# A change to a kernel

A Trainium2 kernel in raw Bass. Each change is traced through the code before it is run; then its result is given, and at the end why.

## The inputs

From the reference program:

~~~python
kernel_name = 'mk_metaformer_d1_conv_nhwc128_115a66'
~~~

The reference program's inputs, by name, type and shape:

~~~text
x: float32 [1, 256, 256, 128]
L0_conv_mask: float32 [1, 256, 256]
L0_conv_gamma: float32 [128]
L0_conv_beta: float32 [128]
L0_conv_Wq: float32 [128, 256]
L0_conv_Wk: float32 [128, 256]
L0_conv_Wv: float32 [128, 256]
L0_conv_Wb: float32 [128, 4]
L0_conv_Wu: float32 [128, 256]
L0_conv_bu: float32 [256]
L0_conv_Wo: float32 [256, 128]
L0_conv_bo: float32 [128]
L0_ffn_router_w: float32 [128, 8]
L0_ffn_router_b: float32 [8]
L0_ffn_expert_w: float32 [8, 128, 128]
L0_ffn_expert_b: float32 [8, 128]
~~~

## The kernel

This version passes the check below. Parts that the changes do not touch are left out, as marked.

~~~python
from contextlib import ExitStack
import concourse.bass as bass
from concourse import mybir
ALU = mybir.AluOpType
ACT = mybir.ActivationFunctionType
F32 = mybir.dt.float32
F32R = mybir.dt.float32r
U32 = mybir.dt.uint32
def metaformer_kernel(nc, x, mask, gamma, beta, Wq, Wk, Wv, Wb, Wu, bu, Wo, bo,
                      router_w, router_b, expert_w, expert_b, eye, iota8, out):
    _, ROWS, L, D = x.shape
    HC = Wq.shape[1]
    H = Wb.shape[1]
    C = HC // H
    E = router_w.shape[1]
    P = 128
    T = L // P
    BLK = HC // P
    PAIRS = ROWS // 2
    SCALE = float(C) ** -0.5
    EPS_X, EPS_LN, EPS_T = 1e-6, 1e-5, 1e-5
    EXC = 3
# ... lines 23 to 26 left out
    with ExitStack() as ctx:
        def sb(name, shape, dt=F32):
            return ctx.enter_context(nc.sbuf_tensor(name, shape, dt))
        def sem(name):
            return ctx.enter_context(nc.semaphore(name))
        def sems(name, n):
            return [sem(f"{name}{k}") for k in range(n)]
        S = [ctx.enter_context(nc.psum_tensor(f"scores{h}", [P, 512], F32)) for h in range(H)]
        G = [ctx.enter_context(nc.psum_tensor(f"general{k}", [P, 512], F32)) for k in range(3)]
        O = ctx.enter_context(nc.psum_tensor("attended", [P, 512], F32))
        ident = sb("ident", [P, P])
        iota = sb("iota", [P, E])
        gam = sb("gam", [P, 1])
        bet = sb("bet", [P, 1])
        bu_half = sb("bu_half", [P, BLK])
        bo_rows = sb("bo_rows", [P, D])
        rb_rows = sb("rb_rows", [P, E])
        eb = sb("eb", [E, D])
# ... lines 45 to 48 left out
        wq = [sb("wq_hi", [P, HC], F32R), sb("wq_lo", [P, HC], F32R)]
        wk = [sb("wk_hi", [P, HC], F32R), sb("wk_lo", [P, HC], F32R)]
        wv = [sb("wv_hi", [P, HC], F32R), sb("wv_lo", [P, HC], F32R)]
        wu = [sb("wu_hi", [P, HC], F32R), sb("wu_lo", [P, HC], F32R)]
        EW = E * D + E
# ... lines 54 to 73 left out
        xt_f = sb("xt_f", [P, L])
        xt = [sb("xt_hi", [P, L], F32R), sb("xt_lo", [P, L], F32R)]
        q2 = [sb("q_hi", [P, BLK * L], F32R), sb("q_lo", [P, BLK * L], F32R)]
        k2 = [sb("k_hi", [P, BLK * L], F32R), sb("k_lo", [P, BLK * L], F32R)]
        v_s = sb("v_s", [P, T, HC])
        th_u = sb("th_u", [P, 2, BLK * L])
        prob = sb("prob", [P, H, T, L])
        neg_max = sb("neg_max", [P, H, T])
        sums = sb("sums", [P, H, T])
        rsum = sb("rsum", [P, H, T])
        pT = sb("pT", [P, H, T * L])
        on = sb("on", [P, T, HC])
        gated = sb("gated", [P, BLK * L])
        x1 = sb("x1", [P, T, D])
        bn2 = sb("bn2", [P, T, 6])
# ... lines 89 to 93 left out
        lg = sb("lg", [P, T, E])
# ... lines 95 to 102 left out
        wt = sb("wt", [P, T, E])
        wT = sb("wT", [E, L])
        Y = sb("Y", [P, T, E * D])
        x1w = sb("x1w", [P, T, D])
# ... lines 107 to 134 left out
        sc_ready = sems("sc_ready", 2)
# ... lines 136 to 138 left out
        q_ready = sem("q_ready")
        k_ready = sem("k_ready")
        u_ready = sem("u_ready")
        v_ready = sem("v_ready")
        tt_ready = sem("tt_ready")
        pv_ready = sem("pv_ready")
        ec_ready = sems("ec_ready", T)
        ea_ready = sems("ea_ready", T)
        eb_ready = sems("eb_ready", T)
        wT_ready = sem("wT_ready")
        wb_ready = sem("wb_ready")
        ot_ready = sem("ot_ready")
        exp_s = sems("exp_s", H)
        xtf_s = sem("xtf_s")
        pT_s = sems("pT_s", H)
        qhi_s = sem("qhi_s")
# ... lines 155 to 157 left out
        wT_s = sem("wT_s")
        thu_s = sem("thu_s")
        v_s_s = sem("v_s_s")
        lgt_s = sems("lgt_s", 2 * H)
        x1_s = sem("x1_s")
        bn2_s = sem("bn2_s")
        mv2_s = sem("mv2_s")
        ve2_s = sem("ve2_s")
        xthi_s = sem("xthi_s")
        tn_s = sem("tn_s")
        qlo_s = sem("qlo_s")
        klo_s = sem("klo_s")
        ttlo_s = sem("ttlo_s")
        rsum_s = sem("rsum_s")
        lg_s = sem("lg_s")
        top_s = sem("top_s")
        topi_s = sem("topi_s")
# ... lines 175 to 177 left out
        oh_s = sem("oh_s")
        ohw_s = sem("ohw_s")
        wt_s = sem("wt_s")
        on_s = sem("on_s")
        yc_s = sems("yc_s", T)
        ya_s = sems("ya_s", T)
        yb_s = sems("yb_s", T)
        x1w_s = sem("x1w_s")
        gated_s = sem("gated_s")
# ... lines 187 to 192 left out
        xtlo_s = sem("xtlo_s")
# ... lines 194 to 196 left out
        out_s = sem("out_s")
        def at(j, off):
            return 2 * j + off
        def till(eng, s, n):
            if isinstance(n, int) and n <= 0:
                return
            eng.wait_ge(s, n)
        def till_alone(eng, s, n):
            till(eng, s, n)
            eng.nop(nofuse=True)
        def one(ap, r):
            return ap[r] if isinstance(r, int) else ap[bass.ds(r, 1)].squeeze(0)
        def drive1(eng, step):
            for m in range(4):
                step(0, m, m)
            with eng.Fori(1, PAIRS // 4) as j:
                for off in range(4):
                    step(j, off, None)
            for m in range(PAIRS, PAIRS + 3):
                step(PAIRS // 4, m - PAIRS, m)
        def stages1(m):
            return [m is None or 0 <= m - k < PAIRS for k in range(4)]
        def drive2(eng, step):
            for i in range(-1, 2):
                step(i // 2, i % 2, i)
            with eng.Fori(1, ROWS // 2 - 1) as j:
                step(j, 0, None)
                step(j, 1, None)
            for i in range(ROWS - 2, ROWS + 2):
                step(i // 2, i % 2, i)
        def stages2(i):
            return [i is None or 0 <= i + 1 - k < ROWS for k in range(4)]
        block = ctx.enter_context(nc.Block())
        @block.sync
        def _(sp):
            for k, w in enumerate((Wq, Wk, Wv, Wu)):
                sp.dma_start(stage_w[:, 0, k * HC:(k + 1) * HC], w).then_inc(w_in, 16)
            sp.dma_start(stage_w[:, 1, :].rearrange("p (e c) -> p e c", e=E),
                         expert_w.rearrange("e d c -> d e c")).then_inc(w_in, 16)
            for dst, src in ((ident[:], eye), (iota[:], iota8),
                             (gam[:], gamma.rearrange("(d a) -> d a", a=1)),
                             (bet[:], beta.rearrange("(d a) -> d a", a=1)),
                             (bo_rows[:], bo.partition_broadcast(P)),
                             (rb_rows[:], router_b.partition_broadcast(P)),
                             (eb[:], expert_b), (wb[:], Wb),
                             (wo[:], Wo.rearrange("(b p) d -> p b d", p=P))):
                sp.dma_start(dst, src).then_inc(small_in, 16)
            with nc.allow_non_contiguous_dma(reason="256 biases"):
                sp.dma_start(bu_half[:], bu.rearrange("(b p) -> p b", p=P)).then_inc(small_in, 16)
            sp.dma_start(mask_q[:], mask.rearrange("a (p t) v -> p (a t) v", t=T)).then_inc(mask_in, 16)
            def step1(j, off, m):
                if not stages1(m)[0]:
                    return
                till(sp, xn1_pool, 4 * j + off - 3)
                till(sp, xn1_act, 4 * j + off - 3)
                sp.dma_start(x1p[:, off], one(x_pair, 4 * j + off)).then_inc(pair_in[off], 16)
                if m == 3:
                    sp.wait_ge(staged, 1)
                    sp.dma_start(stage_w[:, 0, 0:E], router_w).then_inc(w_in, 16)
            drive1(sp, step1)
            for r in range(2):
                sp.dma_start(xin[:, r], x_row[r]).then_inc(x_in[r], 16)
            def step2(j, off, i):
                _, b, _, d = stages2(i)
                if b and (i is None or i + 2 < ROWS):
                    till(sp, xb_s, at(j, off) + 1)
                    sp.dma_start(xin[:, off], one(x_row, at(j, off) + 2)).then_inc(x_in[off], 16)
                if d:
                    till(sp, out_s, at(j, off) - 1)
                    sp.dma_start(one(out_row, at(j, off) - 2), outb[:, off]).then_inc(stored[off], 16)
            drive2(sp, step2)
            for k in range(2):
                sp.wait_ge(stored[k], 16 * ROWS // 2)
        @block.tensor
        def _(pe):
            def transpose(dst, src):
                return nc.tensor.transpose(dst, src, ident[:])
# ... lines 274 to 307 left out
            def split_product(dst, left, right, lo_left=None, lo_right=None):
                nc.tensor.matmul(dst, left[0], right[0], start=True, stop=False)
                if lo_left:
                    pe.wait_ge(*lo_left)
                nc.tensor.matmul(dst, left[1], right[0], start=False, stop=False)
                if lo_right:
                    pe.wait_ge(*lo_right)
                return nc.tensor.matmul(dst, left[0], right[1], start=False, stop=True)
            def step2(j, off, i):
# ... lines 317 to 319 left out
                def scores(pair):
                    if pair == 0:
                        till(pe, qhi_s, nb)
                        till(pe, khi_s, nb)
                        till(pe, qlo_s, nb)
                        till(pe, klo_s, nb)
                    till(pe, ya_s[pair], nb - 2)
                    till(pe, yb_s[pair], nb - 2)
                    if pair == 0:
                        till(pe, pT_s[H - 1], nb - 1)
                    for a in range(T):
                        for kp, qp in ((0, 0), (1, 0), (0, 1)):
                            for e in range(2):
                                rows = slice(e * C, (e + 1) * C)
                                mm = nc.tensor.matmul(
                                    S[2 * pair + e][:, a * L:(a + 1) * L],
                                    k2[kp][rows, pair * L + a * P:pair * L + (a + 1) * P],
                                    q2[qp][rows, pair * L:(pair + 1) * L],
                                    start=(kp, qp) == (0, 0), stop=(kp, qp) == (0, 1))
                    mm.then_inc(sc_ready[pair], 1)
                def probs_transposed(h):
                    till(pe, exp_s[h], nb)
                    for a in range(T):
                        for t in range(T):
                            mm = transpose(S[h][:, t * L + a * P:t * L + (a + 1) * P],
                                           prob[:, h, a, t * P:(t + 1) * P])
                    mm.then_inc(pt_ready[h], 1)
                def attend(h):
                    till(pe, pT_s[h], nb)
                    for a in range(T):
                        for t in range(T):
                            mm = nc.tensor.matmul(O[:, a * HC + h * C:a * HC + (h + 1) * C],
                                                  pT[:, h, t * L + a * P:t * L + (a + 1) * P],
                                                  v_s[:, t, h * C:(h + 1) * C], start=t == 0, stop=t == T - 1)
                    if h == H - 1:
                        mm.then_inc(pv_ready, 1)
                def project_rows(bank, w, ready, lo=None):
                    for b in range(BLK):
                        cols = slice(b * P, (b + 1) * P)
                        mm = split_product(bank[:, b * L:(b + 1) * L], [w[0][:, cols], w[1][:, cols]],
                                           [xt[0][:], xt[1][:]], lo_right=lo if b == 0 else None)
                    mm.then_inc(ready, 1)
                def experts(bank, t, first, width, ready):
                    cols = slice(first * D, first * D + width)
                    toks = slice(t * P, (t + 1) * P)
                    split_product(bank[:, 0:width], [tt[0][:, toks], tt[1][:, toks]],
                                  [we[0][:, cols], we[1][:, cols]]).then_inc(ready, 1)
                if B:
                    scores(0)
                if A:
                    till(pe, xn_s, na)
                    till(pe, yc_s[1], nc_ - 1)
                    if not Cc:
                        till(pe, xtf_s, na - 1)
                    for t in range(T):
                        mm = transpose(G[2][:, t * P:(t + 1) * P], xn[:, 1 - off, t])
                    mm.then_inc(xt_ready, 1)
                if Cc:
                    till(pe, gated_s, nc_)
                    till(pe, x1w_s, nc_ - 1)
                    if B and (i is None or i >= 1):
                        till(pe, v_s_s, nb)
                    for a in range(T):
                        for b in range(BLK):
                            mm = nc.tensor.matmul(G[0][:, a * D:(a + 1) * D],
                                                  gated[:, b * L + a * P:b * L + (a + 1) * P], wo[:, b, :],
                                                  start=b == 0, stop=b == BLK - 1)
                    mm.then_inc(wo_ready, 1)
                if B:
                    scores(1)
                    probs_transposed(0)
                    probs_transposed(1)
                if A:
                    till(pe, gated_s, nc_)
                    till(pe, xthi_s, na)
                    project_rows(G[1], wq, q_ready, lo=(xtlo_s, na))
                if B:
                    till(pe, on_s, nb - 1)
                    till(pe, thu_s, nb)
                    till(pe, v_s_s, nb)
                    attend(0)
                    attend(1)
                if Cc:
                    till(pe, tn_s, nc_)
                    if A:
                        till(pe, xtf_s, na)
                    for t in range(T):
                        mm = transpose(G[2][:, t * P:(t + 1) * P], tn[:, t])
                    mm.then_inc(tt_ready, 1)
                if B:
                    probs_transposed(2)
                    probs_transposed(3)
                if A:
                    if Cc:
                        till(pe, x1_s, nc_)
                    else:
                        till(pe, v_s_s, nb)
                    project_rows(G[0], wk, k_ready)
                if Cc:
                    till(pe, tthi_s, nc_)
                    till(pe, ttlo_s, nc_)
                    if A:
                        till(pe, qlo_s, na)
                    experts(G[1], 0, 2 * EXC, 2 * D + E, ec_ready[0])
                    experts(G[2], 1, 2 * EXC, 2 * D + E, ec_ready[1])
                if B:
                    attend(2)
                    attend(3)
                if A:
                    till(pe, klo_s, na)
                    for t in range(T):
                        toks = slice(t * P, (t + 1) * P)
                        mm = split_product(G[0][:, t * HC:(t + 1) * HC], [xt[0][:, toks], xt[1][:, toks]],
                                           [wv[0][:], wv[1][:]])
                    mm.then_inc(v_ready, 1)
                if Cc:
                    if B:
                        till(pe, pT_s[0], nb)
                    experts(S[0], 0, 0, EXC * D, ea_ready[0])
                if A:
                    till(pe, on_s, nb)
                    project_rows(O, wu, u_ready)
                if Cc:
                    if B:
                        till(pe, pT_s[1], nb)
                    experts(S[1], 0, EXC, EXC * D, eb_ready[0])
                    till(pe, wt_s, nc_)
                    if A:
                        till(pe, v_s_s, na)
                    else:
                        till(pe, x1_s, nc_)
                    for t in range(T):
                        mm = transpose(G[0][0:E, t * P:(t + 1) * P], wt[:, t])
                    mm.then_inc(wT_ready, 1)
                    if B:
                        till(pe, pT_s[2], nb)
                    experts(S[2], 1, 0, EXC * D, ea_ready[1])
                    till(pe, wT_s, nc_)
                    for a in range(T):
                        mm = nc.tensor.matmul(G[0][:, a * D:(a + 1) * D], wT[:, a * P:(a + 1) * P], eb[:],
                                              start=True, stop=True)
                    mm.then_inc(wb_ready, 1)
                    if B:
                        till(pe, pT_s[3], nb)
                    experts(S[3], 1, EXC, EXC * D, eb_ready[1])
                if B:
                    till(pe, on_s, nb)
                    if Cc:
                        till(pe, yc_s[0], nc_)
                    elif A:
                        till(pe, qlo_s, na)
                    for b in range(BLK):
                        for a in range(T):
                            mm = transpose(G[1][:, b * L + a * P:b * L + (a + 1) * P], on[:, a, b * P:(b + 1) * P])
                    mm.then_inc(ot_ready, 1)
            drive2(pe, step2)
        @block.scalar
        def _(act):
            def step1(j, off, m):
# ... lines 479 to 489 left out
                if s2:
# ... lines 491 to 493 left out
                    nc.scalar.activation(xt1[:, par], G[par][:], ACT.Identity, bias=bet[:], scale=gam[:])\
                        .then_inc(xt1_s, 1)
            act.wait_ge(small_in, 16 * 10)
            drive1(act, step1)
            act.wait_ge(tables, 1)
            def step2(j, off, i):
                A, B, Cc, Dd = stages2(i)
                row = at(j, off)
                na, nb, nc_ = row + 2, row + 1, row
                def exps(h, a):
                    till(act, lgt_s[2 * h + a], nb)
                    if h == 0 and a == 0:
                        till(act, rsum_s, nb - 1)
                    ex = nc.scalar.activation(prob[:, h, a], prob[:, h, a], ACT.Exp, scale=-1.0,
                                              bias=neg_max[:, h, a:a + 1], accum_out=sums[:, h, a:a + 1])
                    if a == T - 1:
                        ex.then_inc(exp_s[h], 1)
                def probs_out(h):
                    till(act, pt_ready[h], nb)
                    till(act, pv_ready, nb - 1)
                    nc.scalar.copy(pT[:, h], S[h][:]).then_inc(pT_s[h], 1)
                if A:
                    till(act, xt_ready, na)
                    till(act, xtlo_s, na - 1)
                    nc.scalar.activation(xt_f[:], G[2][:, 0:L], ACT.Identity, bias=bet[:], scale=gam[:])\
                        .then_inc(xtf_s, 1)
                if B:
                    exps(0, 0)
                    exps(1, 0)
                    exps(0, 1)
                    exps(1, 1)
                if B:
                    exps(2, 0)
                    probs_out(0)
                    probs_out(1)
                    exps(3, 0)
                    exps(2, 1)
                    exps(3, 1)
                if Cc:
                    till(act, tt_ready, nc_)
                    till(act, eb_ready[1], nc_ - 1)
                    nc.scalar.copy(tt[0][:], G[2][:, 0:L]).then_inc(tthi_s, 1)
                if A:
                    till(act, q_ready, na)
                    till(act, sc_ready[1], nb)
                    nc.scalar.copy(q2[0][:], G[1][:]).then_inc(qhi_s, 1)
                if B:
                    probs_out(2)
                    probs_out(3)
                if A:
                    till(act, k_ready, na)
                    nc.scalar.copy(k2[0][:], G[0][:]).then_inc(khi_s, 1)
                if Cc:
                    till(act, gap_s, nc_)
                    nc.scalar.activation(th_g[:], gap[:], ACT.Tanh, scale=0.5).then_inc(thg_s, 1)
                if A:
                    till(act, v_ready, na)
                    till(act, pv_ready, nb)
                    nc.scalar.copy(v_s[:].rearrange("p t c -> p (t c)"), G[0][:]).then_inc(v_s_s, 1)
                    till(act, u_ready, na)
                    till(act, gated_s, nc_)
                    for b in range(BLK):
                        last = nc.scalar.activation(th_u[:, 1 - off, b * L:(b + 1) * L], O[:, b * L:(b + 1) * L],
                                                    ACT.Tanh, bias=bu_half[:, b:b + 1], scale=0.5)
                    last.then_inc(thu_s, 1)
                if Cc:
                    till(act, wT_ready, nc_)
                    till(act, wb_ready, nc_ - 1)
                    nc.scalar.copy(wT[:], G[0][0:E, 0:L]).then_inc(wT_s, 1)
            drive2(act, step2)
        @block.vector
        def _(dve):
            V = nc.vector
            V.memset(neg_half[:], -0.5).then_inc(consts, 1)
            dve.wait_ge(small_in, 16 * 10)
            V.tensor_scalar(bu_half[:], bu_half[:], 0.5, None, ALU.mult).then_inc(scaled, 1)
            V.tensor_scalar(wo[:], wo[:], 0.5, None, ALU.mult).then_inc(scaled, 1)
            dve.wait_ge(w_in, 16 * 5)
            V.tensor_scalar(stage_w[:, 0, 0:HC], stage_w[:, 0, 0:HC], -SCALE, None, ALU.mult).then_inc(scaled, 1)
# ... lines 573 to 642 left out
            def step2(j, off, i):
                A, B, Cc, Dd = stages2(i)
                row = at(j, off)
                na, nb, nc_ = row + 2, row + 1, row
                def logits(h, a):
                    till(dve, sc_ready[h // 2], nb)
                    till_alone(dve, pt_ready[h], nb - 1)
                    V.tensor_tensor_reduce(prob[:, h, a], S[h][:, a * L:(a + 1) * L], neg_bias[:, h, a], 1.0, 0.0,
                                           ALU.add, ALU.min, neg_max[:, h, a:a + 1]).then_inc(lgt_s[2 * h + a], 1)
                if B:
                    logits(0, 0)
                    logits(1, 0)
                if A:
                    till(dve, xtf_s, na)
                    till(dve, u_ready, na - 1)
                    V.tensor_copy(xt[0][:], xt_f[:]).then_inc(xthi_s, 1)
                if B:
                    logits(0, 1)
                    logits(1, 1)
                if Cc:
                    till(dve, wo_ready, nc_)
                    till(dve, xb_s, nc_)
                    till(dve, x1w_s, nc_ - 1)
                    mrow = maskT[:].rearrange("p s a t -> p (s a) t")
                    for t in range(T):
                        last = V.scalar_tensor_tensor(x1[:, t], G[0][:, t * D:(t + 1) * D],
                                                      mrow[:, bass.ds(row - 1, 1), t], xb[:, 1 - off, t],
                                                      ALU.mult, ALU.add)
                    last.then_inc(x1_s, 1)
                if B:
                    logits(2, 0)
                if Cc:
                    till(dve, x1_s, nc_)
                    for t in range(T):
                        last = V.bn_stats(bn2[:, t], x1[:, t])
                    last.then_inc(bn2_s, 1)
                if B:
                    logits(3, 0)
                if Cc:
                    till_alone(dve, bn2_s, nc_)
                    for t in range(T):
                        last = V.bn_aggr(mv2[:, t], bn2[:, t])
                    last.then_inc(mv2_s, 1)
                if B:
                    logits(2, 1)
                if Cc:
                    till(dve, mv2_s, nc_)
                    V.tensor_scalar(ve2[:], mv2[:, :, 1], EPS_T, None, ALU.add).then_inc(ve2_s, 1)
                if B:
                    logits(3, 1)
                if Cc:
                    till(dve, rstd2_s, nc_)
                    till(dve, tt_ready, nc_ - 1)
                    for t in range(T):
                        last = V.tensor_scalar(tn[:, t], x1[:, t], mv2[:, t, 0:1], rstd2[:, t:t + 1],
                                               ALU.subtract, ALU.mult)
                    last.then_inc(tn_s, 1)
                if Cc:
                    till(dve, tthi_s, nc_)
                    V.tensor_tensor(tt[1][:], G[2][:, 0:L], tt[0][:].bitcast(F32), ALU.subtract).then_inc(ttlo_s, 1)
                if A:
                    till(dve, qhi_s, na)
                    V.tensor_tensor(q2[1][:], G[1][:], q2[0][:].bitcast(F32), ALU.subtract).then_inc(qlo_s, 1)
                if A:
                    till(dve, khi_s, na)
                    V.tensor_tensor(k2[1][:], G[0][:], k2[0][:].bitcast(F32), ALU.subtract).then_inc(klo_s, 1)
                if B:
                    till(dve, exp_s[H - 1], nb)
                    till(dve, on_s, nb - 1)
                    V.reciprocal(rsum[:], sums[:]).then_inc(rsum_s, 1)
                if Cc:
                    for t in range(T):
                        till(dve, ec_ready[t], nc_)
                        last = V.tensor_tensor(lg[:, t], G[1 + t][:, 2 * D:2 * D + E], rb_rows[:], ALU.add)
                    last.then_inc(lg_s, 1)
                    till_alone(dve, lg_s, nc_)
                    for t in range(T):
                        last = V.max(top[:, t], lg[:, t])
                    last.then_inc(top_s, 1)
                    till_alone(dve, top_s, nc_)
                    till_alone(dve, thg_s, nc_ - 1)
                    V.tensor_tensor(gap[:], top[:, :, 0], top[:, :, 1], ALU.subtract).then_inc(gap_s, 1)
                    for t in range(T):
                        last = V.max_index(topi[:, t], top[:, t], lg[:, t])
                    last.then_inc(topi_s, 1)
                    till(dve, topi_s, nc_)
                    V.tensor_copy(topf[:], topi[:, :, 0:2]).then_inc(topf_s, 1)
                    till(dve, topf_s, nc_)
                    till(dve, wt_s, nc_ - 1)
                    V.tensor_tensor(oh[:], iota[:].unsqueeze(1).unsqueeze(1).to_broadcast([P, T, 2, E]),
                                    topf[:].unsqueeze(3).to_broadcast([P, T, 2, E]), ALU.is_equal).then_inc(oh_s, 1)
                if B:
                    till(dve, pv_ready, nb)
                    till(dve, rsum_s, nb)
                    till(dve, ot_ready, nb - 1)
                    V.tensor_tensor(on[:].rearrange("p t (h c) -> p t h c", h=H),
                                    O[:].rearrange("p (t h c) -> p t h c", t=T, h=H),
                                    rsum[:].rearrange("p h t -> p t h").unsqueeze(3).to_broadcast([P, T, H, C]),
                                    ALU.mult).then_inc(on_s, 1)
                if Cc:
                    till(dve, thg_s, nc_)
                    V.tensor_scalar(w12[:, :, 0], th_g[:], 0.5, 0.5, ALU.mult, ALU.add)
                    V.tensor_scalar(w12[:, :, 1], th_g[:], -0.5, 0.5, ALU.mult, ALU.add).then_inc(w12_s, 1)
                    till(dve, w12_s, nc_)
                    V.tensor_tensor(ohw[:], oh[:], w12[:].unsqueeze(3).to_broadcast([P, T, 2, E]), ALU.mult)\
# ... lines 748 to 750 left out
                    V.tensor_tensor(wt[:], ohw[:, :, 0], ohw[:, :, 1], ALU.add).then_inc(wt_s, 1)
                    def weigh(bank, t, first, n, ready, done):
                        till(dve, ready, nc_)
                        V.tensor_tensor(Y[:, t, first * D:(first + n) * D].rearrange("p (e c) -> p e c", e=n),
                                        bank[:, 0:n * D].rearrange("p (e c) -> p e c", e=n),
                                        wt[:, t, first:first + n].unsqueeze(2).to_broadcast([P, n, D]),
                                        ALU.mult).then_inc(done, 1)
                    till(dve, wt_s, nc_)
                    till(dve, ysum_s, nc_ - 1)
                    for t in range(T):
                        weigh(G[1 + t], t, 2 * EXC, 2, ec_ready[t], yc_s[t])
                    for t in range(T):
                        weigh(S[2 * t], t, 0, EXC, ea_ready[t], ya_s[t])
                        weigh(S[2 * t + 1], t, EXC, EXC, eb_ready[t], yb_s[t])
                        if t == 0:
                            till(dve, wb_ready, nc_)
                            till(dve, out_s, nc_ - 1)
                            V.tensor_tensor(x1w[:].rearrange("p t c -> p (t c)"), G[0][:, 0:T * D],
                                            x1[:].rearrange("p t c -> p (t c)"), ALU.add).then_inc(x1w_s, 1)
                if B:
                    till(dve, ot_ready, nb)
                    till(dve, thu_s, nb)
                    till(dve, wo_ready, nb - 1)
                    V.scalar_tensor_tensor(gated[:], th_u[:, off], 1.0, G[1][:], ALU.add, ALU.mult)\
                        .then_inc(gated_s, 1)
            drive2(dve, step2)
        @block.gpsimd
        def _(pool):
            Q = nc.gpsimd
# ... lines 780 to 861 left out
_INS = ['x', 'L0_conv_mask', 'L0_conv_gamma', 'L0_conv_beta', 'L0_conv_Wq', 'L0_conv_Wk', 'L0_conv_Wv', 'L0_conv_Wb',
        'L0_conv_Wu', 'L0_conv_bu', 'L0_conv_Wo', 'L0_conv_bo', 'L0_ffn_router_w', 'L0_ffn_router_b',
        'L0_ffn_expert_w', 'L0_ffn_expert_b']
def kernel(**inputs):
# ... lines 866 to 872 left out
    given["iota8"] = _np.tile(_np.arange(8, dtype=_np.float32), (128, 1))
    arrays, args = {}, []
    for name, a in given.items():
        arrays[f"in_{name}_dram"] = a
        args.append(nc.dram_tensor(f"in_{name}_dram", a.shape, _mybir.dt.from_np(a.dtype), kind="ExternalInput").ap())
    args.append(nc.dram_tensor("out_0_dram", given["x"].shape, _mybir.dt.float32, kind="ExternalOutput").ap())
# ... lines 879 to 882 left out
~~~

## The check

Each version is built for the chip and then run in the instruction-level simulator with its race detector on. The run must end, and the outputs must be finite and agree with the reference within bounds. A version can fail by a data race, a semaphore race, a deadlock, NaN or inf, wrong values, a read of memory that it has not written, or a refusal by the build. The simulator fills memory that was never written with NaN and refuses most reads of bytes that still belong to an earlier tile. The race detector takes semaphore waits and drains, with what follows from them, as order. Queue order serves between TensorE's matmuls and transposes, except in the row-tile case below; on another engine it does not order a compute instruction's write after an earlier compute instruction's read, whatever the distance. It also counts as data races, when nothing orders them, two engines on one PSUM bank and 32-partition quadrant, reads included; two matmuls from different row tiles of one tiling mode into one bank and quadrant; and two Pool instructions in which different Q7 cores both read or both write the same 16 partitions, the cores being counted from each operand's start partition. A wait on an engine's compute instruction covers its earlier compute instructions. Most reads of SBUF or PSUM bytes last written under another tensor's name are refused, padding included.

## Change 1, to the kernel above

~~~diff
--- before.py
+++ after.py
@@ -34,6 +34,7 @@
         S = [ctx.enter_context(nc.psum_tensor(f"scores{h}", [P, 512], F32)) for h in range(H)]
         G = [ctx.enter_context(nc.psum_tensor(f"general{k}", [P, 512], F32)) for k in range(3)]
         O = ctx.enter_context(nc.psum_tensor("attended", [P, 512], F32))
+        EC_BANK = (S[1], G[1])
         ident = sb("ident", [P, P])
         iota = sb("iota", [P, E])
         gam = sb("gam", [P, 1])
@@ -82,7 +83,6 @@
         sums = sb("sums", [P, H, T])
         rsum = sb("rsum", [P, H, T])
         pT = sb("pT", [P, H, T * L])
-        on = sb("on", [P, T, HC])
         gated = sb("gated", [P, BLK * L])
         x1 = sb("x1", [P, T, D])
         bn2 = sb("bn2", [P, T, 6])
@@ -147,7 +147,6 @@
         eb_ready = sems("eb_ready", T)
         wT_ready = sem("wT_ready")
         wb_ready = sem("wb_ready")
-        ot_ready = sem("ot_ready")
         exp_s = sems("exp_s", H)
         xtf_s = sem("xtf_s")
         pT_s = sems("pT_s", H)
@@ -168,7 +167,7 @@
         qlo_s = sem("qlo_s")
         klo_s = sem("klo_s")
         ttlo_s = sem("ttlo_s")
-        rsum_s = sem("rsum_s")
+        rsum_s = sems("rsum_s", H)
         lg_s = sem("lg_s")
         top_s = sem("top_s")
         topi_s = sem("topi_s")
@@ -178,7 +177,7 @@
         oh_s = sem("oh_s")
         ohw_s = sem("ohw_s")
         wt_s = sem("wt_s")
-        on_s = sem("on_s")
+        prob_s = sems("prob_s", H)
         yc_s = sems("yc_s", T)
         ya_s = sems("ya_s", T)
         yb_s = sems("yb_s", T)
@@ -323,10 +322,15 @@
                         till(pe, khi_s, nb)
                         till(pe, qlo_s, nb)
                         till(pe, klo_s, nb)
-                    till(pe, ya_s[pair], nb - 2)
-                    till(pe, yb_s[pair], nb - 2)
                     if pair == 0:
-                        till(pe, pT_s[H - 1], nb - 1)
+                        till(pe, ya_s[0], nb - 2)
+                        till(pe, yc_s[0], nb - 2)
+                        till(pe, thu_s, nb)
+                        till(pe, pT_s[1], nb - 1)
+                    else:
+                        till(pe, ya_s[1], nb - 2)
+                        till(pe, yb_s[1], nb - 2)
+                        till(pe, pT_s[3], nb - 1)
                     for a in range(T):
                         for kp, qp in ((0, 0), (1, 0), (0, 1)):
                             for e in range(2):
@@ -338,27 +342,30 @@
                                     start=(kp, qp) == (0, 0), stop=(kp, qp) == (0, 1))
                     mm.then_inc(sc_ready[pair], 1)
                 def probs_transposed(h):
-                    till(pe, exp_s[h], nb)
+                    till(pe, prob_s[h], nb)
                     for a in range(T):
                         for t in range(T):
                             mm = transpose(S[h][:, t * L + a * P:t * L + (a + 1) * P],
                                            prob[:, h, a, t * P:(t + 1) * P])
                     mm.then_inc(pt_ready[h], 1)
-                def attend(h):
-                    till(pe, pT_s[h], nb)
-                    for a in range(T):
-                        for t in range(T):
-                            mm = nc.tensor.matmul(O[:, a * HC + h * C:a * HC + (h + 1) * C],
-                                                  pT[:, h, t * L + a * P:t * L + (a + 1) * P],
-                                                  v_s[:, t, h * C:(h + 1) * C], start=t == 0, stop=t == T - 1)
-                    if h == H - 1:
+                def attend(pair):
+                    till(pe, pT_s[2 * pair], nb)
+                    till(pe, pT_s[2 * pair + 1], nb)
+                    for t in range(T):
+                        for e in range(2):
+                            h = 2 * pair + e
+                            mm = nc.tensor.matmul(O[e * C:(e + 1) * C, pair * L:(pair + 1) * L],
+                                                  v_s[:, t, h * C:(h + 1) * C], pT[:, h, t * L:(t + 1) * L],
+                                                  start=t == 0, stop=t == T - 1)
+                    if pair == 1:
                         mm.then_inc(pv_ready, 1)
-                def project_rows(bank, w, ready, lo=None):
-                    for b in range(BLK):
+                def project_rows(bank, w, ready, blocks=range(BLK), lo=None):
+                    for b in blocks:
                         cols = slice(b * P, (b + 1) * P)
                         mm = split_product(bank[:, b * L:(b + 1) * L], [w[0][:, cols], w[1][:, cols]],
                                            [xt[0][:], xt[1][:]], lo_right=lo if b == 0 else None)
-                    mm.then_inc(ready, 1)
+                    if b == BLK - 1:
+                        mm.then_inc(ready, 1)
                 def experts(bank, t, first, width, ready):
                     cols = slice(first * D, first * D + width)
                     toks = slice(t * P, (t + 1) * P)
@@ -368,17 +375,16 @@
                     scores(0)
                 if A:
                     till(pe, xn_s, na)
-                    till(pe, yc_s[1], nc_ - 1)
-                    if not Cc:
-                        till(pe, xtf_s, na - 1)
+                    till(pe, x1w_s, nc_ - 1)
+                    till(pe, v_s_s, nb)
                     for t in range(T):
                         mm = transpose(G[2][:, t * P:(t + 1) * P], xn[:, 1 - off, t])
                     mm.then_inc(xt_ready, 1)
                 if Cc:
                     till(pe, gated_s, nc_)
-                    till(pe, x1w_s, nc_ - 1)
-                    if B and (i is None or i >= 1):
-                        till(pe, v_s_s, nb)
+                    till(pe, yb_s[0], nc_ - 1)
+                    if B:
+                        till(pe, klo_s, nb)
                     for a in range(T):
                         for b in range(BLK):
                             mm = nc.tensor.matmul(G[0][:, a * D:(a + 1) * D],
@@ -387,22 +393,34 @@
                     mm.then_inc(wo_ready, 1)
                 if B:
                     scores(1)
+                if A:
+                    till(pe, yc_s[1], nc_ - 1)
+                    till(pe, qlo_s, nb)
+                    till(pe, xthi_s, na)
+                    project_rows(G[1], wq, q_ready, lo=(xtlo_s, na))
+                if B:
                     probs_transposed(0)
                     probs_transposed(1)
                 if A:
-                    till(pe, gated_s, nc_)
-                    till(pe, xthi_s, na)
-                    project_rows(G[1], wq, q_ready, lo=(xtlo_s, na))
-                if B:
-                    till(pe, on_s, nb - 1)
-                    till(pe, thu_s, nb)
+                    if B:
+                        till(pe, pT_s[0], nb)
+                    project_rows(S[0], wu, u_ready)
+                    if Cc:
+                        till(pe, x1_s, nc_)
+                    else:
+                        till(pe, klo_s, nb)
+                    project_rows(G[0], wk, k_ready, blocks=range(1))
+                if B:
+                    till(pe, gated_s, nb - 1)
                     till(pe, v_s_s, nb)
                     attend(0)
-                    attend(1)
                 if Cc:
                     till(pe, tn_s, nc_)
                     if A:
                         till(pe, xtf_s, na)
+                    else:
+                        till(pe, v_s_s, nb)
+                        till(pe, x1w_s, nc_ - 1)
                     for t in range(T):
                         mm = transpose(G[2][:, t * P:(t + 1) * P], tn[:, t])
                     mm.then_inc(tt_ready, 1)
@@ -410,68 +428,58 @@
                     probs_transposed(2)
                     probs_transposed(3)
                 if A:
-                    if Cc:
-                        till(pe, x1_s, nc_)
-                    else:
-                        till(pe, v_s_s, nb)
-                    project_rows(G[0], wk, k_ready)
+                    project_rows(G[0], wk, k_ready, blocks=range(1, BLK))
                 if Cc:
                     till(pe, tthi_s, nc_)
                     till(pe, ttlo_s, nc_)
+                    if B:
+                        till(pe, pT_s[1], nb)
+                    experts(S[1], 0, 2 * EXC, 2 * D + E, ec_ready[0])
                     if A:
                         till(pe, qlo_s, na)
-                    experts(G[1], 0, 2 * EXC, 2 * D + E, ec_ready[0])
-                    experts(G[2], 1, 2 * EXC, 2 * D + E, ec_ready[1])
-                if B:
-                    attend(2)
-                    attend(3)
-                if A:
-                    till(pe, klo_s, na)
+                    experts(G[1], 1, 2 * EXC, 2 * D + E, ec_ready[1])
+                if B:
+                    attend(1)
+                if A:
+                    if Cc:
+                        till(pe, ttlo_s, nc_)
+                    else:
+                        till(pe, xtf_s, na)
                     for t in range(T):
                         toks = slice(t * P, (t + 1) * P)
-                        mm = split_product(G[0][:, t * HC:(t + 1) * HC], [xt[0][:, toks], xt[1][:, toks]],
+                        mm = split_product(G[2][:, t * HC:(t + 1) * HC], [xt[0][:, toks], xt[1][:, toks]],
                                            [wv[0][:], wv[1][:]])
                     mm.then_inc(v_ready, 1)
                 if Cc:
-                    if B:
+                    if A:
+                        till(pe, thu_s, na)
+                    elif B:
                         till(pe, pT_s[0], nb)
                     experts(S[0], 0, 0, EXC * D, ea_ready[0])
-                if A:
-                    till(pe, on_s, nb)
-                    project_rows(O, wu, u_ready)
-                if Cc:
-                    if B:
-                        till(pe, pT_s[1], nb)
-                    experts(S[1], 0, EXC, EXC * D, eb_ready[0])
+                    if A:
+                        till(pe, klo_s, na)
+                    else:
+                        till(pe, x1_s, nc_)
+                    experts(G[0], 0, EXC, EXC * D, eb_ready[0])
                     till(pe, wt_s, nc_)
                     if A:
                         till(pe, v_s_s, na)
                     else:
-                        till(pe, x1_s, nc_)
-                    for t in range(T):
-                        mm = transpose(G[0][0:E, t * P:(t + 1) * P], wt[:, t])
+                        till(pe, ttlo_s, nc_)
+                    for t in range(T):
+                        mm = transpose(G[2][0:E, t * P:(t + 1) * P], wt[:, t])
                     mm.then_inc(wT_ready, 1)
                     if B:
                         till(pe, pT_s[2], nb)
                     experts(S[2], 1, 0, EXC * D, ea_ready[1])
-                    till(pe, wT_s, nc_)
-                    for a in range(T):
-                        mm = nc.tensor.matmul(G[0][:, a * D:(a + 1) * D], wT[:, a * P:(a + 1) * P], eb[:],
-                                              start=True, stop=True)
-                    mm.then_inc(wb_ready, 1)
                     if B:
                         till(pe, pT_s[3], nb)
                     experts(S[3], 1, EXC, EXC * D, eb_ready[1])
-                if B:
-                    till(pe, on_s, nb)
-                    if Cc:
-                        till(pe, yc_s[0], nc_)
-                    elif A:
-                        till(pe, qlo_s, na)
-                    for b in range(BLK):
-                        for a in range(T):
-                            mm = transpose(G[1][:, b * L + a * P:b * L + (a + 1) * P], on[:, a, b * P:(b + 1) * P])
-                    mm.then_inc(ot_ready, 1)
+                    till(pe, wT_s, nc_)
+                    for a in range(T):
+                        mm = nc.tensor.matmul(G[2][:, a * D:(a + 1) * D], wT[:, a * P:(a + 1) * P], eb[:],
+                                              start=True, stop=True)
+                    mm.then_inc(wb_ready, 1)
             drive2(pe, step2)
         @block.scalar
         def _(act):
@@ -502,8 +510,7 @@
                 na, nb, nc_ = row + 2, row + 1, row
                 def exps(h, a):
                     till(act, lgt_s[2 * h + a], nb)
-                    if h == 0 and a == 0:
-                        till(act, rsum_s, nb - 1)
+                    till(act, rsum_s[h], nb - 1)
                     ex = nc.scalar.activation(prob[:, h, a], prob[:, h, a], ACT.Exp, scale=-1.0,
                                               bias=neg_max[:, h, a:a + 1], accum_out=sums[:, h, a:a + 1])
                     if a == T - 1:
@@ -519,24 +526,31 @@
                         .then_inc(xtf_s, 1)
                 if B:
                     exps(0, 0)
+                    exps(0, 1)
                     exps(1, 0)
-                    exps(0, 1)
                     exps(1, 1)
-                if B:
                     exps(2, 0)
                     probs_out(0)
                     probs_out(1)
+                    exps(2, 1)
                     exps(3, 0)
-                    exps(2, 1)
+                if A:
+                    till(act, q_ready, na)
+                    till(act, sc_ready[1], nb)
+                    nc.scalar.copy(q2[0][:], G[1][:]).then_inc(qhi_s, 1)
+                if B:
                     exps(3, 1)
+                if A:
+                    till(act, u_ready, na)
+                    till(act, gated_s, nc_)
+                    for b in range(BLK):
+                        last = nc.scalar.activation(th_u[:, 1 - off, b * L:(b + 1) * L], S[0][:, b * L:(b + 1) * L],
+                                                    ACT.Tanh, bias=bu_half[:, b:b + 1], scale=0.5)
+                    last.then_inc(thu_s, 1)
                 if Cc:
                     till(act, tt_ready, nc_)
                     till(act, eb_ready[1], nc_ - 1)
                     nc.scalar.copy(tt[0][:], G[2][:, 0:L]).then_inc(tthi_s, 1)
-                if A:
-                    till(act, q_ready, na)
-                    till(act, sc_ready[1], nb)
-                    nc.scalar.copy(q2[0][:], G[1][:]).then_inc(qhi_s, 1)
                 if B:
                     probs_out(2)
                     probs_out(3)
@@ -549,17 +563,11 @@
                 if A:
                     till(act, v_ready, na)
                     till(act, pv_ready, nb)
-                    nc.scalar.copy(v_s[:].rearrange("p t c -> p (t c)"), G[0][:]).then_inc(v_s_s, 1)
-                    till(act, u_ready, na)
-                    till(act, gated_s, nc_)
-                    for b in range(BLK):
-                        last = nc.scalar.activation(th_u[:, 1 - off, b * L:(b + 1) * L], O[:, b * L:(b + 1) * L],
-                                                    ACT.Tanh, bias=bu_half[:, b:b + 1], scale=0.5)
-                    last.then_inc(thu_s, 1)
+                    nc.scalar.copy(v_s[:].rearrange("p t c -> p (t c)"), G[2][:]).then_inc(v_s_s, 1)
                 if Cc:
                     till(act, wT_ready, nc_)
                     till(act, wb_ready, nc_ - 1)
-                    nc.scalar.copy(wT[:], G[0][0:E, 0:L]).then_inc(wT_s, 1)
+                    nc.scalar.copy(wT[:], G[2][0:E, 0:L]).then_inc(wT_s, 1)
             drive2(act, step2)
         @block.vector
         def _(dve):
@@ -649,16 +657,27 @@
                     till_alone(dve, pt_ready[h], nb - 1)
                     V.tensor_tensor_reduce(prob[:, h, a], S[h][:, a * L:(a + 1) * L], neg_bias[:, h, a], 1.0, 0.0,
                                            ALU.add, ALU.min, neg_max[:, h, a:a + 1]).then_inc(lgt_s[2 * h + a], 1)
+                def norm_sums(h):
+                    till(dve, exp_s[h], nb)
+                    till(dve, prob_s[h], nb - 1)
+                    V.reciprocal(rsum[:, h], sums[:, h]).then_inc(rsum_s[h], 1)
+                def norm_probs(h):
+                    till(dve, rsum_s[h], nb)
+                    for a in range(T):
+                        last = V.tensor_scalar(prob[:, h, a], prob[:, h, a], rsum[:, h, a:a + 1], None, ALU.mult)
+                    last.then_inc(prob_s[h], 1)
                 if B:
                     logits(0, 0)
+                    logits(0, 1)
+                if A:
+                    till(dve, xtf_s, na)
+                    till(dve, v_ready, na - 1)
+                    V.tensor_copy(xt[0][:], xt_f[:]).then_inc(xthi_s, 1)
+                if B:
                     logits(1, 0)
-                if A:
-                    till(dve, xtf_s, na)
-                    till(dve, u_ready, na - 1)
-                    V.tensor_copy(xt[0][:], xt_f[:]).then_inc(xthi_s, 1)
-                if B:
-                    logits(0, 1)
                     logits(1, 1)
+                    norm_sums(0)
+                    norm_probs(0)
                 if Cc:
                     till(dve, wo_ready, nc_)
                     till(dve, xb_s, nc_)
@@ -670,26 +689,31 @@
                                                       ALU.mult, ALU.add)
                     last.then_inc(x1_s, 1)
                 if B:
+                    norm_sums(1)
+                if Cc:
+                    till(dve, x1_s, nc_)
+                    V.bn_stats(bn2[:, 0], x1[:, 0])
+                if B:
+                    norm_probs(1)
+                if Cc:
+                    V.bn_stats(bn2[:, 1], x1[:, 1]).then_inc(bn2_s, 1)
+                if B:
                     logits(2, 0)
-                if Cc:
-                    till(dve, x1_s, nc_)
-                    for t in range(T):
-                        last = V.bn_stats(bn2[:, t], x1[:, t])
-                    last.then_inc(bn2_s, 1)
-                if B:
-                    logits(3, 0)
+                    logits(2, 1)
                 if Cc:
                     till_alone(dve, bn2_s, nc_)
                     for t in range(T):
                         last = V.bn_aggr(mv2[:, t], bn2[:, t])
                     last.then_inc(mv2_s, 1)
                 if B:
-                    logits(2, 1)
+                    logits(3, 0)
                 if Cc:
                     till(dve, mv2_s, nc_)
                     V.tensor_scalar(ve2[:], mv2[:, :, 1], EPS_T, None, ALU.add).then_inc(ve2_s, 1)
                 if B:
                     logits(3, 1)
+                    norm_sums(2)
+                    norm_probs(2)
                 if Cc:
                     till(dve, rstd2_s, nc_)
                     till(dve, tt_ready, nc_ - 1)
@@ -697,23 +721,22 @@
                         last = V.tensor_scalar(tn[:, t], x1[:, t], mv2[:, t, 0:1], rstd2[:, t:t + 1],
                                                ALU.subtract, ALU.mult)
                     last.then_inc(tn_s, 1)
+                if B:
+                    norm_sums(3)
+                    norm_probs(3)
+                if A:
+                    till(dve, qhi_s, na)
+                    V.tensor_tensor(q2[1][:], G[1][:], q2[0][:].bitcast(F32), ALU.subtract).then_inc(qlo_s, 1)
                 if Cc:
                     till(dve, tthi_s, nc_)
                     V.tensor_tensor(tt[1][:], G[2][:, 0:L], tt[0][:].bitcast(F32), ALU.subtract).then_inc(ttlo_s, 1)
                 if A:
-                    till(dve, qhi_s, na)
-                    V.tensor_tensor(q2[1][:], G[1][:], q2[0][:].bitcast(F32), ALU.subtract).then_inc(qlo_s, 1)
-                if A:
                     till(dve, khi_s, na)
                     V.tensor_tensor(k2[1][:], G[0][:], k2[0][:].bitcast(F32), ALU.subtract).then_inc(klo_s, 1)
-                if B:
-                    till(dve, exp_s[H - 1], nb)
-                    till(dve, on_s, nb - 1)
-                    V.reciprocal(rsum[:], sums[:]).then_inc(rsum_s, 1)
                 if Cc:
                     for t in range(T):
                         till(dve, ec_ready[t], nc_)
-                        last = V.tensor_tensor(lg[:, t], G[1 + t][:, 2 * D:2 * D + E], rb_rows[:], ALU.add)
+                        last = V.tensor_tensor(lg[:, t], EC_BANK[t][:, 2 * D:2 * D + E], rb_rows[:], ALU.add)
                     last.then_inc(lg_s, 1)
                     till_alone(dve, lg_s, nc_)
                     for t in range(T):
@@ -731,14 +754,6 @@
                     till(dve, wt_s, nc_ - 1)
                     V.tensor_tensor(oh[:], iota[:].unsqueeze(1).unsqueeze(1).to_broadcast([P, T, 2, E]),
                                     topf[:].unsqueeze(3).to_broadcast([P, T, 2, E]), ALU.is_equal).then_inc(oh_s, 1)
-                if B:
-                    till(dve, pv_ready, nb)
-                    till(dve, rsum_s, nb)
-                    till(dve, ot_ready, nb - 1)
-                    V.tensor_tensor(on[:].rearrange("p t (h c) -> p t h c", h=H),
-                                    O[:].rearrange("p (t h c) -> p t h c", t=T, h=H),
-                                    rsum[:].rearrange("p h t -> p t h").unsqueeze(3).to_broadcast([P, T, H, C]),
-                                    ALU.mult).then_inc(on_s, 1)
                 if Cc:
                     till(dve, thg_s, nc_)
                     V.tensor_scalar(w12[:, :, 0], th_g[:], 0.5, 0.5, ALU.mult, ALU.add)
@@ -758,21 +773,22 @@
                     till(dve, wt_s, nc_)
                     till(dve, ysum_s, nc_ - 1)
                     for t in range(T):
-                        weigh(G[1 + t], t, 2 * EXC, 2, ec_ready[t], yc_s[t])
-                    for t in range(T):
-                        weigh(S[2 * t], t, 0, EXC, ea_ready[t], ya_s[t])
-                        weigh(S[2 * t + 1], t, EXC, EXC, eb_ready[t], yb_s[t])
-                        if t == 0:
-                            till(dve, wb_ready, nc_)
-                            till(dve, out_s, nc_ - 1)
-                            V.tensor_tensor(x1w[:].rearrange("p t c -> p (t c)"), G[0][:, 0:T * D],
-                                            x1[:].rearrange("p t c -> p (t c)"), ALU.add).then_inc(x1w_s, 1)
-                if B:
-                    till(dve, ot_ready, nb)
+                        weigh(EC_BANK[t], t, 2 * EXC, 2, ec_ready[t], yc_s[t])
+                if B:
+                    till(dve, pv_ready, nb)
                     till(dve, thu_s, nb)
                     till(dve, wo_ready, nb - 1)
-                    V.scalar_tensor_tensor(gated[:], th_u[:, off], 1.0, G[1][:], ALU.add, ALU.mult)\
+                    V.scalar_tensor_tensor(gated[:], th_u[:, off], 1.0, O[:], ALU.add, ALU.mult)\
                         .then_inc(gated_s, 1)
+                if Cc:
+                    weigh(S[0], 0, 0, EXC, ea_ready[0], ya_s[0])
+                    weigh(G[0], 0, EXC, EXC, eb_ready[0], yb_s[0])
+                    weigh(S[2], 1, 0, EXC, ea_ready[1], ya_s[1])
+                    weigh(S[3], 1, EXC, EXC, eb_ready[1], yb_s[1])
+                    till(dve, wb_ready, nc_)
+                    till(dve, out_s, nc_ - 1)
+                    V.tensor_tensor(x1w[:].rearrange("p t c -> p (t c)"), G[2][:, 0:T * D],
+                                    x1[:].rearrange("p t c -> p (t c)"), ALU.add).then_inc(x1w_s, 1)
             drive2(dve, step2)
         @block.gpsimd
         def _(pool):
~~~

### Trace

1. The diff, hunk by hunk.
   - New name `EC_BANK = (S[1], G[1])`. The buffer `on` and the semaphores `ot_ready` and `on_s` go. `rsum_s` becomes four, and four `prob_s` are added.
   - PE `scores`: new waits on `ya_s[0]`, `yc_s[0]`, `thu_s`, `pT_s[1]`, `pT_s[3]`.
   - `probs_transposed` waits on `prob_s`. `attend` takes a pair and writes O transposed. `project_rows` takes `blocks`.
   - PE body: the q product moves earlier, u goes to S[0], k is split into two blocks, v goes to G[2], experts go to S[1], G[1], S[0], G[0], S[2], S[3], and wT and wb go to G[2]. The `tn` transpose gains an `else` branch. The `on` transposes go.
   - ACT: exps are reordered, with a per-head `rsum_s` wait. th_u reads S[0]; v_s and wT read G[2].
   - DVE: `norm_sums` and `norm_probs` are new, `xt[0]` waits on `v_ready`, stages are reordered, `gated` reads O, and weigh and x1w change banks.

2. Shapes. The index arithmetic fits H=4, C=64, HC=256, L=256, T=2, BLK=2, D=128, E=8. In `attend`, `v_s[:, t, h*C:(h+1)*C]` is [128, 64] and `pT[:, h, t*L:(t+1)*L]` is [128, 256]. The output `O[e*C:(e+1)*C, pair*L:(pair+1)*L]` is [64, 256] at partition 0 or 64. Channel 128·pair+64·e+c lands on partition 64e+c in column block `pair`, the layout of `th_u` block b. The two open groups use different quadrants, and the Trainium skill's PSUM page says groups in different quadrants of one bank are independent. Pair 0 is complete before pair 1's `start` clears bits. The layout is right.

3. Is prob ordered through normalisation? `norm_sums(h)` waits `exp_s[h]`; `norm_probs` waits `rsum_s[h]`; PE waits `prob_s[h]`. The next `logits` overwrites prob after `pt_ready[h]` nb-1, which follows `prob_s`. The next exp overwrites sums after `rsum_s[h]` nb-1. The next reciprocal overwrites rsum after `prob_s[h]` nb-1. Closed.

4. Bank S[0] and S[1], middle step with nb=n, na=n+1, nc_=n-1. The earlier users of S[0] in the previous step end in th_u (`thu_s` n) and weigh (`ya_s[0]` n-2). S[1]'s end in `pT_s[1]` n-1 and `yc_s[0]` n-2. `scores(0)` waits for exactly these. Within the step, u waits `pT_s[0]` n, experts S[0] waits `thu_s` na, and experts S[1] waits `pT_s[1]` n. Closed.

5. Bank G[0]: wo waits `yb_s[0]` n-2 and `klo_s` n; k block 0 waits `x1_s` nc_; experts G[0] waits `klo_s` na. G[1]: q waits `yc_s[1]` n-2 and `qlo_s` n; experts waits `qlo_s` na. The split k product writes disjoint columns, and `k_ready` is raised only at b=1. `project_rows(..., blocks=range(1))` raises nothing. Closed.

6. Bank G[2], with A true: the xn transpose waits `x1w_s` n-2 and `v_s_s` n; tn waits `xtf_s` na; v waits `ttlo_s`; wT waits `v_s_s` na; wb waits `wT_s`. O is rewritten after `gated_s` nb-1. These hold in a middle step. The branches with A false need the last trips.

7. Last trips. `drive2` ends with `for i in range(ROWS - 2, ROWS + 2)`. `stages2` gives:
   - i=ROWS-2: A, B, Cc, Dd all true.
   - i=ROWS-1: A needs i+1 < ROWS, so it is false; B and Cc are true.
   - i=ROWS: B needs i < ROWS, so it is false; Cc tests ROWS-1 and is true.
   - i=ROWS+1: only Dd.

   The counts come from `na, nb, nc_ = row + 2, row + 1, row`, printed for ACT and DVE. PE's three header lines 317-319 are left out, but PE's printed waits use the same names. For example `till(pe, xn_s, na)` at i=-1 means row 1, and `till(pe, prob_s[h], nb)` meets DVE's nb-th increment.

8. How often is `v_s_s` raised? Only at `nc.scalar.copy(v_s..., G[2][:]).then_inc(v_s_s, 1)` under `if A`, for i=-1 to ROWS-2. That is ROWS increments, so its final value is ROWS.

9. The new lines on PE under `if Cc`:
   `else: till(pe, v_s_s, nb); till(pe, x1w_s, nc_ - 1)`.
   At i=ROWS-1, nb=ROWS and the wait is met. At i=ROWS, A is false and Cc true, row = 2·(ROWS//2)+0 = ROWS, so nb = ROWS+1. PE waits for `v_s_s` ≥ ROWS+1, one more than is ever reached. Does `till` clamp it? It skips only `n <= 0`. Does a B guard cover it? The branch hangs on `if A` alone. Other PE waits on nb are inside `if B` or `if A`, as in `if B: till(pe, klo_s, nb)`, and those do not run at i=ROWS.

10. What follows: PE never issues `tt_ready` for row ROWS. ACT stands at `till(act, tt_ready, nc_)` with nc_=ROWS, and DVE at `till(dve, tthi_s, nc_)`. The last row's experts and x1w never happen. SP's final wait `stored[k]` at `16 * ROWS // 2` depends on that last output, whose producing lines on Pool are left out.

11. Is there an earlier stall or race? In a middle step ACT issues exps(2,1), exps(3,0), q, exps(3,1), u, then tt. DVE needs `exp_s[2]` before tn, and `exp_s[3]` before qlo; both precede ACT's tt wait. PE issues q, probs 0 and 1, u, k block 0 and attend(0) ahead of tt, so no cycle forms. `gated` needs `pv_ready`, and attend(1) needs only `pT_s` and earlier experts. `xt[0]` waits `v_ready` na-1, the last reader now. Pool's write of `xt_lo` is left out and is not judged. `bn_stats` for t=0 carries no increment, but the t=1 one on the same engine covers it. No earlier fault shows.

12. Weighing: the steady state and the prologue are ordered. The drain at i=ROWS holds an unsatisfiable wait, certain on every schedule and met before any wrong output can be compared. The only doubt is PE's left-out header and the unseen Pool lines. The forecast is a hang near the end of the run.

Verdict before the run: it deadlocks (chance of passing: 4 in 100).

### Result

The version deadlocked.

~~~text
DeadlockException: Deadlock detected!
simulate(): machine quiescent with 8 timeline(s) still parked — deadlock:
  The program has branches, so an instruction said to be still to come may never run.
  Core 0: PE is stuck at I-1183 (EventSemaphore, just before kernel.py:272): v_s_s (Sem169) is 256 and must be >= 257. Everything found on this core that adds to it has run; ACT I-1587 (TensorCopy, kernel.py:566) is the last in program order.
  Core 0: ACT is stuck at I-1636 (EventSemaphore, just before kernel.py:553): tt_ready (Sem144) is 255 and must be >= 256. PE I-1185 (Matmult, kernel.py:272) would add 1, but comes 2 instructions after I-1183, where PE is stuck.
  Core 0: DVE is stuck at I-2696 (TensorTensor, kernel.py:732): tthi_s (Sem165) is 255 and must be >= 256. ACT I-1637 (TensorCopy, kernel.py:553) would add 1, but comes 1 instruction after I-1636, where ACT is stuck.
  Core 0: PL is stuck at I-3117 (EventSemaphore, just before kernel.py:850): yc_s0 (Sem204) is 255 and must be >= 256. DVE I-2728 (TensorTensor, kernel.py:769) would add 1, but comes 20 instructions after I-2696, where DVE is stuck.
  Core 0: SP is stuck at I-179 (DMACopy, kernel.py:265): out_s (Sem222) is 255 and must be >= 256. PL I-3130 (TensorTensor, kernel.py:861) would add 1, but comes 8 instructions after I-3117, where PL is stuck.
~~~

## Trying a fix

Step 9 found it: PE's I-1183 is the new `till(pe, v_s_s, nb)` at i=ROWS=256, where `nb` is 257 and `v_s_s` (Sem169) ends at 256. The other four waits follow. Only steps with B have this count to wait for.

~~~diff
--- before.py
+++ after.py
@@ -420,5 +420,6 @@
                         till(pe, xtf_s, na)
                     else:
-                        till(pe, v_s_s, nb)
+                        if B:
+                            till(pe, v_s_s, nb)
                         till(pe, x1w_s, nc_ - 1)
                     for t in range(T):
~~~

At i=ROWS-1 the wait for 256 still runs and orders ACT's last read of G[2]. At i=ROWS it is skipped, and `x1w_s` at ROWS-1 covers DVE's last read of that bank; `wT_s` already covered ACT's. The other printed PE waits on `nb` stand under A or B, and every remaining Cc count is reachable. The risk is a race or a wrong value that the deadlock hid, likely small. Chance of passing: 88 in 100.

The patched version passed the check.

The run confirms that the `B` guard removes the deadlock and that no race or wrong value was hidden behind it; no chip run is shown. It cures the fault and gives up nothing. At i=255 the kept wait adds no order: PE already met `till(pe, v_s_s, na)` for 256 at i=254. The forecast's "orders ACT's last read of G[2]" is false there: ACT's `wT` copy follows the `v_s` copy, and `wT_s` covers it.

## Why change 1 failed

A wait for at least a count must ask for no more increments than its producer makes. `v_s_s` is raised under `if A`, so a count `nb` above zero is reachable only on trips where `B` holds. The code's own counts give this rule. Before the change, the projection into `v_s` used G[0], and the `tn` transposes made no `v_s_s` wait; the old `till(pe, v_s_s, nb)` in the `wo` block stood behind `if B`.

A chip would hang too: the Trainium skill's debugging page ("Debugging Trainium Hangs") lists unsatisfiable semaphore waits as a cause of hangs.

The trace in hindsight. The forecast was right. Steps 8 and 9 decided it and hold: the increments counted in step 8 fall one short of the count that step 9 works out. Step 10's chain through ACT and DVE is also as reported. Step 1 is wrong on two details of the new waits of `scores`. It lists `ya_s[0]`, but the old `till(pe, ya_s[pair], nb - 2)` already made that wait for pair 0. It lists `pT_s[3]`, but that is the old `till(pe, pT_s[H - 1], nb - 1)`, moved from pair 0 to pair 1. Step 10 names only SP's final `stored[k]` wait as dependent; the message places SP earlier, at an output DMA.

The result settles the doubt in step 12 about the left-out PE header. Step 11's finding of no earlier stall or race is supported by the patched version's pass, which also covers the `xt_lo` write that the step left unjudged.

To carry over. When a software-pipelined loop gains a wait in a branch guarded by one stage but counted by another stage's row, evaluate it on each drain trip and compare it with the producer's total number of increments.
